# A change to a kernel

A Trainium2 kernel in Tile for eight cores. Each change is traced through the code before it is run; then its result is given, and at the end why.

## The inputs

From the reference program:

~~~python
kernel_name = 'mk_prb_d1_jaxref_r8_47fc06'
~~~

The reference program's inputs, by name, type and shape, before any split over the cores:

~~~text
L0_attn_hidden_states: bfloat16 [1, 1024, 256]
L0_attn_Wq_down: bfloat16 [64, 256]
L0_attn_bq_down: bfloat16 [64]
L0_attn_Wkv_down: bfloat16 [64, 256]
L0_attn_bkv_down: bfloat16 [64]
L0_attn_Wq_up: bfloat16 [128, 64]
L0_attn_bq_up: bfloat16 [128]
L0_attn_Wk_up: bfloat16 [128, 64]
L0_attn_bk_up: bfloat16 [128]
L0_attn_Wv_up: bfloat16 [256, 64]
L0_attn_bv_up: bfloat16 [256]
L0_attn_Wo: bfloat16 [256, 256]
L0_attn_bo: bfloat16 [256]
L0_ffn_router_w: bfloat16 [8, 256]
L0_ffn_gate_up_proj: bfloat16 [8, 256, 1024]
L0_ffn_down_proj: bfloat16 [8, 512, 256]
L0_ffn_shared_gate_w: bfloat16 [256, 512]
L0_ffn_shared_up_w: bfloat16 [256, 512]
L0_ffn_shared_down_w: bfloat16 [512, 256]
~~~

## The kernel

This version passes the check below. Lines that stand in the diff are not repeated here, as marked.

~~~python
import numpy as np
import ml_dtypes
from contextlib import ExitStack
import concourse.bass as bass
import concourse.tile as tile
from concourse import mybir
BF = mybir.dt.bfloat16
F32 = mybir.dt.float32
ALU = mybir.AluOpType
ACT = mybir.ActivationFunctionType
AX = mybir.AxisListType
ENG = mybir.EngineType
bf16 = ml_dtypes.bfloat16
P = 128
NT = 8
H = 256
CAP = 64
SHIFT = 40.0
def input_shard_spec():
# ... lines 20 to 40 stand in the diff
    tok = (np.arange(P)[None, :] * NT + np.arange(NT)[:, None]).astype(np.float64)
# ... lines 42 to 66 stand in the diff
    eio_d = nc.inline_tensor(np.tile(np.arange(8, dtype=np.float32), (P, 2)), name="eiota")
    hof_d = nc.inline_tensor(np.array([[0.0], [256.0]], np.float32), name="halfoff")
    with ExitStack() as st:
        sb = st.enter_context(tc.sbuf_pool(name="sb", bufs=1))
        wk = st.enter_context(tc.sbuf_pool(name="wk", bufs=2))
        pt_pool = st.enter_context(tc.sbuf_pool(name="ptp", bufs=8))
        sc_ps = st.enter_context(tc.psum_pool(name="scps", bufs=2))
        ms_ps = st.enter_context(tc.psum_pool(name="msps", bufs=2))
        av_ps = st.enter_context(tc.psum_pool(name="avps", bufs=1))
        fa_ps = st.enter_context(tc.psum_pool(name="faps", bufs=1))
        def T(shape, dt, name):
            return sb.tile(shape, dt, name=name)
        def ms(shape, dt, name):
            return ms_ps.tile(shape, dt, tag="ms", name=name)
        def flat(t):
            return t[:].rearrange("p a b -> p (a b)")
# ... lines 83 to 92 stand in the diff
        nhalf = T([P, 6], F32, "nhalf")
        dum = T([P, 2], F32, "dum")
        V.memset(warm[:], 0.0)
# ... lines 96 to 133 stand in the diff
        nc.sync.dma_start(out=wr[:], in_=ins["L0_ffn_router_w"][:, :])
        nc.sync.dma_start(out=cpc[:], in_=cpc_d[:, :])
        eiota = T([P, 2, 8], F32, "eiota_sb")
# ... lines 137 to 149 stand in the diff
        wo = T([P, 2, H], BF, "wo")
        bo = T([1, H], BF, "bo")
        for e in range(4):
            nc.sync.dma_start(
                out=wg[e][:],
                in_=ins["L0_ffn_gate_up_proj"].rearrange("e (c p) f -> p (e c) f", p=P)[
                    :, bass.ds(half * 8 + e * 2, 2), :
                ],
            )
        for e in range(4):
            nc.sync.dma_start(
                out=wd[e][:],
                in_=ins["L0_ffn_down_proj"].rearrange("e (c p) h -> p (e c) h", p=P)[
                    :, bass.ds(half * 16 + e * 4, 4), :
                ],
            )
            if e == 0:
# ... lines 167 to 178 stand in the diff
        st.enter_context(
            tc.manual_schedule(engines={ENG.PE, ENG.Activation, ENG.DVE, ENG.Pool})
        )
        wps = av_ps.tile([P, 512], F32, tag="av", name="wps")
        def dummy(n, cols=512):
            for _ in range(n):
                PE.matmul(wps[:, 0:cols], lhsT=warm[:, 0:128], rhs=warm[:, 0:cols], start=True, stop=True)
        def clear(ap, n):
            PE.matmul(
                ap, lhsT=warm[0:1, 0:128], rhs=warm[0:1, 0:n], start=True, stop=False,
                skip_group_check=True,
            )
        stats = T([P, 10, 6], F32, "stats")
        mv = T([P, 10, 2], F32, "mv")
        rstd = T([P, 10], F32, "rstd")
        xn = T([P, 10, H], BF, "xn")
        def src(t):
            return x_sb[:, t, :] if t < 8 else xm[:, t - 8, :]
        def stat(t):
            V.bn_stats(stats[:, t, :], src(t))
        def rs(t0, n):
            for t in range(t0, t0 + n):
                V.bn_aggr(mv[:, t, :], stats[:, t, :])
            V.tensor_scalar(rstd[:, t0 : t0 + n], mv[:, t0 : t0 + n, 1], 1e-5, None, ALU.add)
            G.tensor_tensor(rstd[:, t0 : t0 + n], rstd[:, t0 : t0 + n], nhalf[:, 0:n], ALU.pow)
        def norm(t):
# ... lines 205 to 299 stand in the diff
            for k in range(2):
                ck = 2 * p + k
                cs = slice(ck * 128, (ck + 1) * 128)
                for g in range(1 if ph == 0 else 2):
                    for j in range(2):
                        r = slice(32 * (hp * 2 + j), 32 * (hp * 2 + j) + 32)
                        if ph == 0:
                            PE.matmul(
                                sp[:, j, k * 256 : (k + 1) * 256], lhsT=kT[r, 0, cs],
                                rhs=q1[r].rearrange("p g q -> p (g q)"), start=True, stop=True,
                            )
                        else:
                            PE.matmul(
                                sp[:, j, k * 256 + g * 128 : k * 256 + (g + 1) * 128],
                                lhsT=kT[r, 1 + g, cs], rhs=q2[r, g, :], start=True, stop=True,
                            )
            pt = pt_pool.tile([P, 2, 2, 2, P], BF, name="pt")
            A.activation(
                pt[:].rearrange("p a b c d -> p (a b c d)"), sp[:].rearrange("p a b -> p (a b)"),
                ACT.Exp, scale=0.25, bias=-SHIFT,
            )
            return pt
        def avmm(i, pt, av):
            ph, p, hp = i // 8, (i % 8) // 2, i % 2
            for k in range(2):
                ck = 2 * p + k
                for j in range(2):
                    for g in range(2):
                        hh = g * 4 + hp * 2 + j
                        PE.matmul(
                            av[:, hh, :], lhsT=pt[:, j, k, g, :], rhs=vaug[:, ck, ph * 8 + hh, :],
                            start=False, stop=ck == 7, skip_group_check=True,
                        )
        an = T([P, 2, P], BF, "an")
        anT = T([P, 2, P], BF, "anT")
        def avnorm(ph, av):
            rc = wk.tile([P, 8], F32, name="rc")
            V.reciprocal(rc[:], av[:, :, 16])
            V.tensor_tensor(
# ... lines 339 to 452 stand in the diff
        for b in range(2):
            V.scalar_tensor_tensor(
                nl[:, b, :], lg[:, 2, :], mv[:, 8 + b, 0:1], lg[:, b, :], ALU.mult, ALU.subtract
            )
        mn = T([P, 2], F32, "mn")
        V.tensor_reduce(mn[:], nl[:], AX.X, ALU.min)
        rk = T([P, 2, 8], F32, "rk")
# ... lines 460 to 482 stand in the diff
        V.tensor_reduce(slot[:], rnk[:], AX.X, ALU.add)
        V.scalar_tensor_tensor(slot[:], idx[:], float(CAP), slot[:], ALU.mult, ALU.add)
        V.tensor_scalar(slot[:], slot[:], hof[:], None, ALU.subtract)
# ... lines 486 to 517 stand in the diff
                PE.matmul(
                    xep[:, c, :], lhsT=xs[:, b, c * 128 : (c + 1) * 128], rhs=p0[:, b, :],
                    start=b == 0, stop=b == 1,
                )
# ... lines 522 to 583 stand in the diff
        groups = [list(range(8))]
        with tc.collective(replica_groups=groups, shared_outs=[yall[:]], sems=1) as cc:
            inc = cc.remote_dma_broadcast_einops(
# ... lines 587 to 601 stand in the diff
        V.tensor_copy(bv[:], bvp[:])
        rowp = ms([1, H], F32, "rowp")
        PE.matmul(rowp[:], lhsT=ones[0:1, 0:1], rhs=bo[:], start=True, stop=False)
        for c in range(2):
            PE.matmul(rowp[:], lhsT=bv[:, c : c + 1], rhs=woT[:, c, :], start=False, stop=c == 1)
# ... lines 607 to 612 stand in the diff
        V.tensor_copy(anT[:, 1, :], atp[:])
        PE.matmul(fin, lhsT=anT[:, 1, :], rhs=woT[:, 1, :], start=False, stop=True, skip_group_check=True)
        xr = T([P, H], F32, "xr")
        V.tensor_tensor(xr[:].unsqueeze(1), yall[:, bass.ds(vpar, 1), :], xm[:, 0:1, :], ALU.add)
        res = T([P, H], BF, "res")
        V.tensor_tensor(res[:], fin, xr[:], ALU.add)
        gat = T([P, 8, H], BF, "gat")
        with tc.collective(replica_groups=groups, shared_outs=[gat[:]], sems=1) as cc:
            inc = cc.remote_dma_broadcast_einops(
                gat[:], res[:], remote_sem=cc.sems[0], repeat="R p f -> S p R f"
            )
            cc.wait_inc(cc.sems[0], inc, acquire=[gat[:]])
        nc.sync.dma_start(out=out[0].rearrange("(p t) h -> p t h", t=NT), in_=gat[:])
~~~

## The check

Each version is built for the chip and then run in the instruction-level simulator with its race detector on. The run must end, and the outputs must be finite and agree with the reference within bounds. A version can fail by a data race, a semaphore race, a deadlock, NaN or inf, wrong values, a read of memory that it has not written, or a refusal by the build. The simulator fills memory that was never written with NaN and refuses most reads of bytes that still belong to an earlier tile. Tile gives a tile its slot at its first write; tiles of one tag take their slots in the order in which the code first writes them, while other ready work may be reordered; a deadlock over slots is found when the kernel is built.

## Change 1, to the kernel above

~~~diff
--- before.py
+++ after.py
@@ -20,21 +20,8 @@
     return {}
 def _consts():
     ident = np.eye(P, dtype=np.float32)
-    sel = np.zeros((P, 5, P), np.float32)
-    for h in range(4):
-        for i in range(16):
-            a, b = 16 * h + i, 64 + 16 * h + i
-            ra, rb = 32 * h + i, 32 * h + 16 + i
-            sel[a, 0, ra] = 1
-            sel[b, 1, rb] = 1
-            sel[a, 2, ra] = sel[a, 2, rb] = 1
-            sel[b, 3, ra] = sel[b, 3, rb] = 1
-            sel[a, 4, ra] = 1
-            sel[b, 4, rb] = 1
     tri = np.triu(np.ones((P, P), np.float32), 1)
     iota = np.broadcast_to(np.arange(256, dtype=np.float32), (P, 256))
-    cpa = np.concatenate([ident, sel[:, 4]], 1).astype(bf16)
-    cpb = np.concatenate([sel[:, 0:4].reshape(P, 512)], 1).astype(bf16)
     cpc = np.concatenate([tri, iota], 1).astype(bf16)
     inv = 1.0 / 10000.0 ** (np.arange(0, 64, 2, dtype=np.float64) / 64)
     inv = np.concatenate([inv, inv])
@@ -42,25 +29,21 @@
     ang = tok[None] * inv[:, None, None]
     c, s = np.cos(ang), np.sin(ang)
     rk = np.zeros((P, 2, NT, P), np.float32)
-    rq = np.zeros((P, NT, 4, P), np.float32)
     for h in range(4):
         r = slice(32 * h, 32 * h + 16)
         r2 = slice(32 * h + 16, 32 * h + 32)
         d = slice(16 * h, 16 * h + 16)
         rk[r, 0], rk[r2, 0] = c[d], s[d]
         rk[r, 1], rk[r2, 1] = s[d], c[d]
-        rq[r, :, 0], rq[r2, :, 0] = c[d], -c[d]
-        rq[r, :, 2], rq[r2, :, 2] = -s[d], s[d]
-        rq[r, :, 1], rq[r2, :, 1] = s[d], s[d]
-        rq[r, :, 3], rq[r2, :, 3] = c[d], c[d]
-    return cpa, cpb, cpc, rk.astype(bf16), rq.astype(bf16)
+    ct, sn = c.transpose(2, 1, 0), s.transpose(2, 1, 0)
+    rq = np.stack([ct, sn, sn, ct], 2)
+    return ident.astype(bf16), cpc, rk.astype(bf16), np.ascontiguousarray(rq).astype(bf16)
 def kernel(tc, ins, outs):
     nc = tc.nc
     x_d = ins["L0_attn_hidden_states"]
     out = outs[0]
-    cpa_np, cpb_np, cpc_np, rk_np, rq_np = _consts()
-    cpa_d = nc.inline_tensor(cpa_np, name="cpa")
-    cpb_d = nc.inline_tensor(cpb_np, name="cpb")
+    id_np, cpc_np, rk_np, rq_np = _consts()
+    id_d = nc.inline_tensor(id_np, name="identc")
     cpc_d = nc.inline_tensor(cpc_np, name="cpc")
     rk_d = nc.inline_tensor(rk_np, name="ropek")
     rq_d = nc.inline_tensor(rq_np, name="ropeq")
@@ -83,10 +66,9 @@
         V, A, G, PE = nc.vector, nc.scalar, nc.gpsimd, nc.tensor
         xap = x_d[0].rearrange("(p t) h -> p t h", t=NT)
         x_sb = T([P, NT, H], BF, "x_sb")
-        cpa = T([P, 256], BF, "cpa_sb")
-        cpb = T([P, 512], BF, "cpb_sb")
+        identt = T([P, P], BF, "ident_sb")
+        ident = identt[:]
         cpc = T([P, 384], BF, "cpc_sb")
-        ident, ek = cpa[:, 0:128], cpa[:, 128:256]
         tri, iota = cpc[:, 0:128], cpc[:, 128:384]
         ones = T([P, P], BF, "ones")
         warm = T([P, 512], BF, "warm")
@@ -96,38 +78,38 @@
         V.memset(dum[:], 0.0)
         V.memset(nhalf[:], -0.5)
         V.memset(ones[:], 1.0)
+        qz = T([P, 2, 4, 2, 16], BF, "qz")
+        V.memset(qz[:], 0.0)
         wu = T([P, 4, 64], BF, "wu")
         wdn = T([64, 2, H], BF, "wdn")
-        A.dma_start(out=cpa[:], in_=cpa_d[:, :])
+        A.dma_start(out=wdn[:, 0, :], in_=ins["L0_attn_Wkv_down"][:, :])
         A.dma_start(out=x_sb[:, 0:2, :], in_=xap[:, 0:2, :])
-        A.dma_start(out=wu[:, 1, :], in_=ins["L0_attn_Wk_up"][:, :])
+        A.dma_start(out=wdn[:, 1, :], in_=ins["L0_attn_Wq_down"][:, :])
+        G.dma_start(out=identt[:], in_=id_d[:, :])
+        G.dma_start(out=wu[:, 0, :], in_=ins["L0_attn_Wk_up"][:, :])
+        G.dma_start(out=wu[:, 3, :], in_=ins["L0_attn_Wq_up"][:, :])
+        G.dma_start(out=wu[:, 1:3, :], in_=ins["L0_attn_Wv_up"].rearrange("(c p) l -> p c l", p=P))
         pid = nc.sync.partition_id()
         half = pid % 2
         par = (pid + 9 - half * 2) % 8
         xm = T([P, 2, H], BF, "xm")
         x_own = xm[:, 0, :]
         nc.sync.dma_start(out=xm[:, 0:1, :], in_=xap[:, bass.ds(pid, 1), :])
-        A.dma_start(out=wdn[:, 0, :], in_=ins["L0_attn_Wkv_down"][:, :])
         A.activation(dum[:, 1:2], dum[:, 0:1], ACT.Exp)
-        G.dma_start(out=cpb[:], in_=cpb_d[:, :])
-        G.dma_start(out=wu[:, 0, :], in_=ins["L0_attn_Wq_up"][:, :])
-        G.dma_start(out=wdn[:, 1, :], in_=ins["L0_attn_Wq_down"][:, :])
         vaug = T([P, NT, 16, 17], BF, "vaug")
         G.memset(vaug[:, :, :, 16:17], 1.0)
         nc.sync.dma_start(out=x_sb[:, 2:4, :], in_=xap[:, 2:4, :])
         nc.sync.dma_start(out=x_sb[:, 4:8, :], in_=xap[:, 4:8, :])
-        bup = T([P, 4], BF, "bup")
+        bur = T([1, 2, P], BF, "bur")
         bdn = T([64, 2], BF, "bdn")
-        nc.sync.dma_start(out=bup[:, 0:1], in_=ins["L0_attn_bq_up"][:].unsqueeze(1))
+        bup = T([P, 2], BF, "bup")
+        nc.sync.dma_start(out=bdn[:, 0:1], in_=ins["L0_attn_bkv_down"][:].unsqueeze(1))
         nc.sync.dma_start(out=bdn[:, 1:2], in_=ins["L0_attn_bq_down"][:].unsqueeze(1))
-        nc.sync.dma_start(out=bup[:, 1:2], in_=ins["L0_attn_bk_up"][:].unsqueeze(1))
-        nc.sync.dma_start(out=bdn[:, 0:1], in_=ins["L0_attn_bkv_down"][:].unsqueeze(1))
-        nc.sync.dma_start(
-            out=wu[:, 2:4, :], in_=ins["L0_attn_Wv_up"].rearrange("(c p) l -> p c l", p=P)
-        )
-        ropeq = T([P, 4, P], BF, "ropeq")
+        nc.sync.dma_start(out=bur[:, 0, :], in_=ins["L0_attn_bk_up"].rearrange("(o d) -> o d", o=1))
+        nc.sync.dma_start(out=bur[:, 1, :], in_=ins["L0_attn_bq_up"].rearrange("(o d) -> o d", o=1))
+        nc.sync.dma_start(out=xm[:, 1:2, :], in_=xap[:, bass.ds(par, 1), :])
+        ropeq = T([P, 4, 64], BF, "ropeq")
         nc.sync.dma_start(out=ropeq[:].unsqueeze(1), in_=rq_d[:, bass.ds(pid, 1), :, :])
-        nc.sync.dma_start(out=xm[:, 1:2, :], in_=xap[:, bass.ds(par, 1), :])
         rope = T([P, 2, NT * P], BF, "rope")
         nc.sync.dma_start(out=rope[:], in_=rk_d.rearrange("p a t q -> p a (t q)"))
         wr = T([8, H], BF, "wr")
@@ -137,13 +119,6 @@
         nc.sync.dma_start(out=flat(eiota), in_=eio_d[:, :])
         hof = T([P, 1], F32, "hof")
         nc.sync.dma_start(out=hof[:], in_=hof_d[bass.ds(half, 1), :].partition_broadcast(P))
-        wsg = T([P, 2, 2, 512], BF, "wsg")
-        nc.sync.dma_start(
-            out=wsg[:, :, 0, :], in_=ins["L0_ffn_shared_gate_w"].rearrange("(c p) f -> p c f", p=P)
-        )
-        nc.sync.dma_start(
-            out=wsg[:, :, 1, :], in_=ins["L0_ffn_shared_up_w"].rearrange("(c p) f -> p c f", p=P)
-        )
         wg = [T([P, 2, 1024], BF, f"wg{e}") for e in range(4)]
         wd = [T([P, 4, H], BF, f"wd{e}") for e in range(4)]
         wsd = T([P, 4, H], BF, "wsd")
@@ -167,12 +142,17 @@
                 nc.sync.dma_start(
                     out=wo[:], in_=ins["L0_attn_Wo"].rearrange("(c p) i -> p c i", p=P)
                 )
+        wsg = T([P, 2, 2, 512], BF, "wsg")
+        nc.sync.dma_start(
+            out=wsg[:, :, 0, :], in_=ins["L0_ffn_shared_gate_w"].rearrange("(c p) f -> p c f", p=P)
+        )
+        nc.sync.dma_start(
+            out=wsg[:, :, 1, :], in_=ins["L0_ffn_shared_up_w"].rearrange("(c p) f -> p c f", p=P)
+        )
         nc.sync.dma_start(
             out=wsd[:], in_=ins["L0_ffn_shared_down_w"].rearrange("(c p) h -> p c h", p=P)
         )
-        nc.sync.dma_start(
-            out=bup[:, 2:4], in_=ins["L0_attn_bv_up"].rearrange("(c p) -> p c", p=P)
-        )
+        nc.sync.dma_start(out=bup[:], in_=ins["L0_attn_bv_up"].rearrange("(c p) -> p c", p=P))
         nc.sync.dma_start(out=bo[:], in_=ins["L0_attn_bo"].rearrange("(o d) -> o d", o=1))
         vpid = nc.vector.partition_id()
         vpar = (vpid + 9 - (vpid % 2) * 2) % 8
@@ -205,95 +185,120 @@
             V.tensor_scalar(
                 xn[:, t, :], src(t), mv[:, t, 0:1], rstd[:, t : t + 1], ALU.subtract, ALU.mult
             )
-        wT = T([64, 2, 512], BF, "wT")
-        kE = T([P, 2, P], BF, "kE")
-        vE = T([P, 2, H], BF, "vE")
-        qE = T([P, 2, 512], BF, "qE")
-        bias = T([P, 5], F32, "bias")
+        wT = T([64, 512], BF, "wT")
+        wc = T([64, 2, H], BF, "wc")
+        wst = T([64, 2, 8], F32, "wst")
+        kvE = T([P, 2, 384], BF, "kvE")
+        qE = T([P, 2, P], BF, "qE")
+        bkq = T([P, 2, P], F32, "bkq")
         q1 = T([P, 2, P], BF, "q1")
         q2 = T([P, 2, P], BF, "q2")
-        xoT = T([P, 2, P], BF, "xoT")
-        xnT = T([P, NT, 2, P], BF, "xnT")
+        xrT = T([P, 2, 2, P], BF, "xrT")
+        xT = T([P, NT, 2, P], BF, "xT")
+        ktok = T([P, NT, P], BF, "ktok")
         kT = T([P, 3, NT * P], BF, "kT")
-        dummy(6)
-        stat(0)
-        stat(1)
-        rs(0, 2)
-        wtp = sc_ps.tile([P, 2, 512], F32, tag="sc", name="wtp")
-        PE.matmul(wtp[0:64, 1, 0:128], lhsT=wu[:, 1, :], rhs=ek, start=True, stop=True)
-        A.copy(wT[:, 1, 0:128], wtp[0:64, 1, 0:128])
-        stat(8)
-        rs(8, 1)
-        dummy(1)
-        kep = ms([P, 2, P], F32, "kep")
-        for c in range(2):
-            PE.matmul(
-                kep[:, c, :], lhsT=wdn[:, 0, c * 128 : (c + 1) * 128], rhs=wT[:, 1, 0:128],
-                start=True, stop=True,
-            )
-        A.copy(kE[:], kep[:])
-        PE.matmul(wtp[0:64, 0, :], lhsT=wu[:, 0, :], rhs=cpb[:], start=True, stop=True)
-        A.copy(wT[:, 0, :], wtp[0:64, 0, :])
-        stat(2)
-        norm(0)
-        norm(1)
-        norm(8)
-        stat(3)
-        rs(2, 2)
-        qep = sc_ps.tile([P, 2, 2, 256], F32, tag="sc", name="qep")
-        def qe(v):
-            for c in range(2):
-                PE.matmul(
-                    qep[:, v, c, :], lhsT=wdn[:, 1, c * 128 : (c + 1) * 128],
-                    rhs=wT[:, 0, v * 256 : (v + 1) * 256], start=True, stop=True,
-                )
-            A.copy(qE[:, :, v * 256 : (v + 1) * 256], qep[:, v])
+        def centre(k):
+            V.bn_stats(wst[:, k, 0:6], wdn[:, k, :])
+            V.bn_aggr(wst[:, k, 6:8], wst[:, k, 0:6])
+            V.tensor_scalar(wc[:, k, :], wdn[:, k, :], wst[:, k, 6:7], None, ALU.subtract)
         def transp(p):
             xp = ms([P, 2, 2, P], BF, "xp")
             for k in range(2):
                 for c in range(2):
-                    PE.transpose(xp[:, k, c, :], xn[:, 2 * p + k, c * 128 : (c + 1) * 128], ident)
+                    PE.transpose(xp[:, k, c, :], x_sb[:, 2 * p + k, c * 128 : (c + 1) * 128], ident)
             return xp
-        def kmm(p):
-            kp = ms([P, 256], F32, "kp")
+        def rawT(b, tile_):
             for c in range(2):
-                PE.matmul(
-                    kp[:], lhsT=kE[:, c, :], rhs=xnT[:, 2 * p : 2 * p + 2, c, :],
-                    start=c == 0, stop=c == 1,
-                )
-            return kp
-        qe(0)
-        xp = transp(0)
-        xop = fa_ps.tile([P, 2, P], BF, tag="fa", name="xop")
-        for c in range(2):
-            PE.transpose(xop[:, c, :], xn[:, 8, c * 128 : (c + 1) * 128], ident)
-        V.tensor_copy(xoT[:], xop[:])
-        A.copy(xnT[:, 0:2], xp[:])
-        bp = ms([P, 5], F32, "bp")
-        for k in range(5):
-            rows = wT[:, 0, k * 128 : (k + 1) * 128] if k < 4 else wT[:, 1, 0:128]
-            b = 0 if k < 4 else 1
+                PE.transpose(tile_[:, c, :], xm[:, b, c * 128 : (c + 1) * 128], ident)
+        dummy(6)
+        centre(0)
+        wtp = fa_ps.tile([64, 512], BF, tag="fa", name="wtp")
+        PE.transpose(wtp[:, 0:128], wu[:, 0, :], ident)
+        PE.transpose(wtp[:, 384:512], wu[:, 3, :], ident)
+        xp0 = transp(0)
+        PE.transpose(wtp[:, 128:256], wu[:, 1, :], ident)
+        PE.transpose(wtp[:, 256:384], wu[:, 2, :], ident)
+        stat(0)
+        stat(1)
+        rs(0, 2)
+        A.copy(wT[:], wtp[:])
+        A.copy(xT[:, 0:2], xp0[:])
+        centre(1)
+        stat(8)
+        rs(8, 1)
+        xop = ms([P, 2, P], BF, "xop")
+        rawT(0, xop)
+        V.tensor_copy(xrT[:, 0], xop[:])
+        cb = sc_ps.tile([P, 2, 512], F32, tag="sc", name="cb")
+        cb2 = sc_ps.tile([P, 2, 512], F32, tag="sc", name="cb2")
+        for c in range(2):
             PE.matmul(
-                bp[:, k : k + 1], lhsT=cpb[:, k * 128 : (k + 1) * 128] if k < 4 else ek,
-                rhs=bup[:, b : b + 1], start=True, stop=False,
-            )
-            PE.matmul(bp[:, k : k + 1], lhsT=rows, rhs=bdn[:, 1 - b : 2 - b], start=False, stop=True)
-        V.tensor_copy(bias[:], bp[:])
-        kp = kmm(0)
-        A.activation(kT[:, 0, 0:256], kp[:], ACT.Identity, bias=bias[:, 4:5])
-        qp = av_ps.tile([P, 4, P], F32, tag="av", name="qp")
-        def qmm(k):
+                cb[:, 0, c * 128 : (c + 1) * 128], lhsT=wc[:, 0, c * 128 : (c + 1) * 128],
+                rhs=wT[:, 0:128], start=True, stop=True,
+            )
+        for c in range(2):
+            PE.matmul(
+                cb[:, 1, c * 128 : (c + 1) * 128], lhsT=wc[:, 1, c * 128 : (c + 1) * 128],
+                rhs=wT[:, 384:512], start=True, stop=True,
+            )
+        for c in range(2):
+            PE.matmul(
+                cb2[:, 0, c * 256 : (c + 1) * 256], lhsT=wc[:, 0, c * 128 : (c + 1) * 128],
+                rhs=wT[:, 128:384], start=True, stop=True,
+            )
+        A.copy(kvE[:, :, 0:128], cb[:, 0, 0:256].rearrange("p (c k) -> p c k", c=2))
+        A.copy(qE[:], cb[:, 1, 0:256].rearrange("p (c k) -> p c k", c=2))
+        for k in range(2):
+            PE.matmul(
+                cb2[:, 1, k * 128 : (k + 1) * 128], lhsT=bdn[:, k : k + 1].broadcast_to([64, P]),
+                rhs=wT[:, 0:128] if k == 0 else wT[:, 384:512], start=True, stop=False,
+            )
+            PE.matmul(
+                cb2[:, 1, k * 128 : (k + 1) * 128], lhsT=ones[0:1, :], rhs=bur[:, k, :],
+                start=False, stop=True,
+            )
+        V.tensor_copy(bkq[:], cb2[:, 1, 0:256].rearrange("p (a b) -> p a b", a=2))
+        A.copy(kvE[:, :, 128:384], cb2[:, 0, :].rearrange("p (c k) -> p c k", c=2))
+        def kmm(t, dst, lo, hi):
             for c in range(2):
-                PE.matmul(
-                    qp[:, k, :], lhsT=qE[:, c, k * 128 : (k + 1) * 128], rhs=xoT[:, c, :],
-                    start=c == 0, stop=c == 1,
-                )
-        qmm(0)
-        qmm(1)
-        V.tensor_tensor(
-            q1[:], qp[:, 0:2, :], bias[:, 0:2].unsqueeze(2).broadcast_to([P, 2, P]), ALU.add
-        )
-        qe(1)
+                PE.matmul(dst, lhsT=xT[:, t, c, :], rhs=kvE[:, c, lo:hi], start=c == 0, stop=c == 1)
+        def kfin(t, src_ps):
+            V.scalar_tensor_tensor(
+                ktok[:, t, :].rearrange("p (h a i) -> p a h i", h=4, a=2),
+                src_ps.rearrange("p (a h i) -> p a h i", a=2, h=4), rstd[:, t : t + 1],
+                bkq[:, 0, :].rearrange("p (a h i) -> p a h i", a=2, h=4), ALU.mult, ALU.add,
+            )
+        def kback(p):
+            kp = ms([P, 256], BF, "kp")
+            for k in range(2):
+                PE.transpose(kp[:, k * 128 : (k + 1) * 128], ktok[:, 2 * p + k, :], ident)
+            V.tensor_copy(kT[:, 0, p * 256 : (p + 1) * 256], kp[:])
+        def vfin(t, src_ps):
+            V.tensor_scalar(
+                vaug[:, t, :, 0:16], src_ps.rearrange("p (h d) -> p h d", d=16),
+                rstd[:, t : t + 1], None, ALU.mult,
+            )
+        kp0 = ms([P, 2, P], F32, "kp0")
+        kmm(0, kp0[:, 0, :], 0, 128)
+        kmm(1, kp0[:, 1, :], 0, 128)
+        qp = fa_ps.tile([P, P], F32, tag="fa", name="qp")
+        for c in range(2):
+            PE.matmul(qp[:], lhsT=xrT[:, 0, c, :], rhs=qE[:, c, :], start=c == 0, stop=c == 1)
+        kfin(0, kp0[:, 0, :])
+        kfin(1, kp0[:, 1, :])
+        for ab in range(2):
+            V.scalar_tensor_tensor(
+                qz[:, ab, :, ab, :], qp[:, ab * 64 : (ab + 1) * 64].rearrange("p (h i) -> p h i", h=4),
+                rstd[:, 8:9], bkq[:, 1, ab * 64 : (ab + 1) * 64].rearrange("p (h i) -> p h i", h=4),
+                ALU.mult, ALU.add,
+            )
+        xp1 = transp(1)
+        A.copy(xT[:, 2:4], xp1[:])
+        kback(0)
+        qzp = fa_ps.tile([P, 2, P], BF, tag="fa", name="qzp")
+        for v in range(2):
+            PE.transpose(qzp[:, v, :], qz[:, v].rearrange("p h a i -> p (h a i)"), ident)
+        V.tensor_copy(q1[:], qzp[:])
         def scores(i):
             ph, p, hp = i // 8, (i % 8) // 2, i % 2
             sp = sc_ps.tile([P, 2, 512], F32, tag="sc", name="sp")
@@ -339,114 +344,112 @@
                 an[:, ph, :].rearrange("p (h d) -> p h d", d=16), av[:, :, 0:16],
                 rc[:].unsqueeze(2).broadcast_to([P, 8, 16]), ALU.mult,
             )
-        def kfinish(p):
-            xp = transp(p)
-            V.tensor_copy(xnT[:, 2 * p : 2 * p + 2], xp[:])
-            kp = kmm(p)
-            V.tensor_scalar(kT[:, 0, p * 256 : (p + 1) * 256], kp[:], bias[:, 4:5], None, ALU.add)
-        def vpair(p):
-            vp = ms([P, 2, H], F32, "vp")
-            for k in range(2):
-                for c in range(2):
-                    PE.matmul(
-                        vp[:, k, :], lhsT=xnT[:, 2 * p + k, c, :], rhs=vE[:, c, :],
-                        start=c == 0, stop=c == 1,
-                    )
-            V.tensor_copy(
-                vaug[:, 2 * p : 2 * p + 2, :, 0:16], vp[:].rearrange("p k (h d) -> p k h d", d=16)
-            )
+        def kv(t):
+            kvp = ms([P, 384], F32, "kvp")
+            kmm(t, kvp[:], 0, 384)
+            kfin(t, kvp[:, 0:128])
+            return kvp
         def krope(g, lo, hi):
             G.tensor_tensor(kT[:, 1 + g, lo:hi], kT[:, 0, lo:hi], rope[:, g, lo:hi], ALU.mult)
+        rt = T([P, 2, 4, 2, 16], BF, "rt")
+        ta = T([P, 2, 64], BF, "ta")
+        tb = T([P, 2, 64], BF, "tb")
+        def qrope():
+            for d, ab in ((ta, 0), (tb, 1)):
+                V.tensor_tensor(
+                    d[:].rearrange("p a (h i) -> p a h i", h=4),
+                    qz[:, ab, :, ab, :].unsqueeze(1).broadcast_to([P, 2, 4, 16]),
+                    ropeq[:, 2 * ab : 2 * ab + 2, :].rearrange("p a (h i) -> p a h i", h=4), ALU.mult,
+                )
+            def hv(t, k):
+                return t[:, k, :].rearrange("p (h i) -> p h i", h=4)
+            V.tensor_tensor(rt[:, 0, :, 0, :], hv(ta, 0), hv(tb, 0), ALU.subtract)
+            V.tensor_tensor(rt[:, 0, :, 1, :], hv(tb, 0), hv(ta, 0), ALU.subtract)
+            V.tensor_tensor(
+                rt[:, 1], hv(ta, 1).unsqueeze(2).broadcast_to([P, 4, 2, 16]),
+                hv(tb, 1).unsqueeze(2).broadcast_to([P, 4, 2, 16]), ALU.add,
+            )
+        def qback():
+            qrp = ms([P, 2, P], BF, "qrp")
+            for g in range(2):
+                PE.transpose(qrp[:, g, :], rt[:, g].rearrange("p h a i -> p (h a i)"), ident)
+            V.tensor_copy(q2[:], qrp[:])
         pts = {}
         pts[0] = scores(0)
         pts[1] = scores(1)
+        stat(2)
+        stat(3)
+        rs(2, 2)
+        vp0 = ms([P, 2, H], F32, "vp0")
+        kmm(0, vp0[:, 0, :], 128, 384)
+        kmm(1, vp0[:, 1, :], 128, 384)
         stat(4)
-        norm(2)
-        norm(3)
         stat(5)
         rs(4, 2)
-        kfinish(1)
+        vfin(0, vp0[:, 0, :])
+        vfin(1, vp0[:, 1, :])
+        kv2 = kv(2)
+        kv3 = kv(3)
+        vfin(2, kv2[:, 128:384])
+        kback(1)
+        vfin(3, kv3[:, 128:384])
         pts[2] = scores(2)
-        vtp = ms([64, 2, P], F32, "vtp")
-        for c in range(2):
-            PE.matmul(vtp[:, c, :], lhsT=wu[:, 2 + c, :], rhs=ident, start=True, stop=True)
-        norm(4)
-        norm(5)
-        V.tensor_copy(wT[:, 1, 128:384], flat(vtp))
+        xp = transp(2)
+        V.tensor_copy(xT[:, 4:6], xp[:])
         pts[3] = scores(3)
+        kv4 = kv(4)
+        kv5 = kv(5)
         stat(6)
-        kfinish(2)
-        vep = ms([P, 2, H], F32, "vep")
-        for c in range(2):
-            PE.matmul(
-                vep[:, c, :], lhsT=wdn[:, 0, c * 128 : (c + 1) * 128], rhs=wT[:, 1, 128:384],
-                start=True, stop=True,
-            )
         stat(7)
         rs(6, 2)
-        V.tensor_copy(vE[:], vep[:])
+        vfin(4, kv4[:, 128:384])
+        kback(2)
         krope(0, 0, 512)
         krope(1, 0, 512)
         fa = fa_ps.tile([P, 512], F32, tag="fa", name="fa")
         clear(fa[:], 512)
         fin = fa[:, 0:256]
         av1 = fa[:, 256:392].rearrange("p (h d) -> p h d", d=17)
+        vfin(5, kv5[:, 128:384])
         pts[4] = scores(4)
-        qmm(2)
-        qmm(3)
-        vpair(0)
-        norm(6)
-        norm(7)
-        pts[5] = scores(5)
+        xp = transp(3)
+        V.tensor_copy(xT[:, 6:8], xp[:])
         avmm(0, pts[0], av1)
         avmm(1, pts[1], av1)
-        kfinish(3)
+        pts[5] = scores(5)
+        kv6 = kv(6)
+        kv7 = kv(7)
+        avmm(2, pts[2], av1)
+        vfin(6, kv6[:, 128:384])
+        kback(3)
+        vfin(7, kv7[:, 128:384])
         krope(0, 512, 1024)
         krope(1, 512, 1024)
+        qrope()
         pts[6] = scores(6)
-        vpair(1)
-        ta = T([P, 2, P], BF, "ta")
-        tb = T([P, 2, P], BF, "tb")
-        for k, d in ((2, ta), (3, tb)):
-            V.scalar_tensor_tensor(
-                d[:], qp[:, k, :].unsqueeze(1).broadcast_to([P, 2, P]), bias[:, k : k + 1],
-                ropeq[:, (k - 2) * 2 : (k - 1) * 2, :], ALU.add, ALU.mult,
-            )
-        V.tensor_tensor(q2[:], ta[:], tb[:], ALU.add)
+        avmm(3, pts[3], av1)
+        qback()
         pts[7] = scores(7)
-        avmm(2, pts[2], av1)
-        avmm(3, pts[3], av1)
-        vpair(2)
+        avmm(4, pts[4], av1)
+        avmm(5, pts[5], av1)
         rtp = ms([P, 2, 8], BF, "rtp")
         for c in range(2):
             PE.transpose(rtp[:, c, :], wr[:, c * 128 : (c + 1) * 128], ident[0:8, 0:8])
         rT = T([P, 2, 8], BF, "rT")
         V.tensor_copy(rT[:], rtp[:])
-        xrp = ms([P, 2, 2, P], BF, "xrp")
-        for b in range(2):
-            for c in range(2):
-                PE.transpose(xrp[:, b, c, :], xm[:, b, c * 128 : (c + 1) * 128], ident)
-        xrT = T([P, 2, 2, P], BF, "xrT")
-        pts[8] = scores(8)
-        V.tensor_copy(xrT[:], xrp[:])
-        avmm(4, pts[4], av1)
-        avmm(5, pts[5], av1)
-        vpair(3)
+        xrp = ms([P, 2, P], BF, "xrp")
+        rawT(1, xrp)
+        V.tensor_copy(xrT[:, 1], xrp[:])
         stat(9)
         rs(9, 1)
+        pts[8] = scores(8)
         lgp = ms([P, 3, 8], F32, "lgp")
         for b in range(2):
             for c in range(2):
                 PE.matmul(lgp[:, b, :], lhsT=xrT[:, b, c, :], rhs=rT[:, c, :], start=c == 0, stop=c == 1)
         for c in range(2):
             PE.matmul(lgp[:, 2, :], lhsT=ones[:], rhs=rT[:, c, :], start=c == 0, stop=c == 1)
-        pts[9] = scores(9)
         avmm(6, pts[6], av1)
-        avmm(7, pts[7], av1)
-        ab = av_ps.tile([P, 512], F32, tag="av", name="ab")
-        clear(ab[:], 512)
-        yp = ab[:, 0:256]
-        av2 = ab[:, 256:392].rearrange("p (h d) -> p h d", d=17)
         lg = T([P, 3, 8], F32, "lg")
         V.tensor_copy(lg[:], lgp[:])
         nl = T([P, 2, 8], F32, "nl")
@@ -460,23 +463,26 @@
         V.tensor_tensor(rk[:], nl[:], mn[:].unsqueeze(2).broadcast_to([P, 2, 8]), ALU.is_gt)
         sco = T([P, 2], F32, "sco")
         V.tensor_tensor(sco[:], mn[:], rstd[:, 8:10], ALU.mult)
-        A.activation(sco[:], sco[:], ACT.Tanh, scale=-0.5)
         V.scalar_tensor_tensor(rk[:], rk[:], 100.0, eiota[:], ALU.mult, ALU.add)
         idx = T([P, 2], F32, "idx")
         V.tensor_reduce(idx[:], rk[:], AX.X, ALU.min)
         sel = T([P, 2, 8], BF, "sel")
         V.tensor_tensor(sel[:], eiota[:], idx[:].unsqueeze(2).broadcast_to([P, 2, 8]), ALU.is_equal)
+        norm(9)
+        norm(8)
+        pts[9] = scores(9)
+        A.activation(sco[:], sco[:], ACT.Tanh, scale=-0.5)
+        avmm(7, pts[7], av1)
+        ab = av_ps.tile([P, 512], F32, tag="av", name="ab")
+        clear(ab[:], 512)
+        yp = ab[:, 0:256]
+        av2 = ab[:, 256:392].rearrange("p (h d) -> p h d", d=17)
         cum = ms([P, 3, 8], F32, "cum")
         PE.matmul(cum[:, 0, :], lhsT=tri, rhs=sel[:, 0, :], start=True, stop=True)
         PE.matmul(cum[:, 1, :], lhsT=tri, rhs=sel[:, 1, :], start=True, stop=False)
         PE.matmul(cum[:, 1, :], lhsT=ones[:], rhs=sel[:, 0, :], start=False, stop=True)
         for b in range(2):
             PE.matmul(cum[:, 2, :], lhsT=ones[:], rhs=sel[:, b, :], start=b == 0, stop=b == 1)
-        norm(9)
-        V.tensor_scalar(sco[:], sco[:], 0.5, 0.5, ALU.mult, ALU.add)
-        xs = T([P, 2, H], BF, "xs")
-        for b in range(2):
-            V.tensor_scalar(xs[:, b, :], xn[:, 8 + b, :], sco[:, b : b + 1], None, ALU.mult)
         rnk = T([P, 2, 8], F32, "rnk")
         V.tensor_tensor(rnk[:], cum[:, 0:2, :], sel[:], ALU.mult)
         slot = T([P, 2], F32, "slot")
@@ -486,32 +492,21 @@
         p0 = T([P, 2, 256], BF, "p0")
         for b in range(2):
             V.tensor_scalar(p0[:, b, :], iota, slot[:, b : b + 1], None, ALU.is_equal)
+        V.tensor_scalar(sco[:], sco[:], 0.5, 0.5, ALU.mult, ALU.add)
+        xs = T([P, 2, H], BF, "xs")
+        for b in range(2):
+            V.tensor_scalar(xs[:, b, :], xn[:, 8 + b, :], sco[:, b : b + 1], None, ALU.mult)
         avnorm(0, av1)
-        def glu(h_out, g_ps, u_ps):
+        def glu(h_out, g_ps, u_ps, n, shp):
             th = wk.tile([P, 512], BF, name="th")
-            A.activation(th[:], g_ps, ACT.Tanh, scale=0.5)
             a = wk.tile([P, 512], BF, name="ga")
-            V.scalar_tensor_tensor(a[:], th[:], 1.0, g_ps, ALU.add, ALU.mult)
-            V.scalar_tensor_tensor(h_out, a[:], 0.5, u_ps, ALU.mult, ALU.mult)
+            def v(t):
+                return t[:, 0:n].rearrange("p (a b) -> p a b", b=shp)
+            A.activation(v(th), g_ps, ACT.Tanh, scale=0.5)
+            V.scalar_tensor_tensor(v(a), v(th), 1.0, g_ps, ALU.add, ALU.mult)
+            V.scalar_tensor_tensor(h_out, v(a), 0.5, u_ps, ALU.mult, ALU.mult)
         pts[10] = scores(10)
         avmm(8, pts[8], av2)
-        sgp = ms([P, 4, P], F32, "sgp")
-        sup = ms([P, 4, P], F32, "sup")
-        def shared(k, dst):
-            for f in range(4):
-                for c in range(2):
-                    PE.matmul(
-                        dst[:, f, :], lhsT=wsg[:, c, k, f * 128 : (f + 1) * 128], rhs=xoT[:, c, :],
-                        start=c == 0, stop=c == 1,
-                    )
-        shared(0, sgp)
-        pts[11] = scores(11)
-        avmm(9, pts[9], av2)
-        shared(1, sup)
-        hs = T([P, 4, P], BF, "hs")
-        glu(flat(hs), flat(sgp), flat(sup))
-        pts[12] = scores(12)
-        avmm(10, pts[10], av2)
         xep = ms([P, 2, 256], F32, "xep")
         for c in range(2):
             for b in range(2):
@@ -522,62 +517,62 @@
         xe = T([P, 2, 256], BF, "xe")
         V.tensor_copy(xe[:], xep[:])
         p0p = ms([P, 2, 2, P], BF, "p0p")
-        for s in range(2):
+        for sl in range(2):
             for b in range(2):
-                PE.transpose(p0p[:, s, b, :], p0[:, b, s * 128 : (s + 1) * 128], ident)
+                PE.transpose(p0p[:, sl, b, :], p0[:, b, sl * 128 : (sl + 1) * 128], ident)
         p0T = T([P, 2, 2, P], BF, "p0T")
         V.tensor_copy(p0T[:], p0p[:])
+        hr = T([P, 4, 256], BF, "hr")
+        def gate_up(e):
+            gu = ms([P, 2, 4, CAP], F32, "gu")
+            for k in range(2):
+                for f in range(4):
+                    for c in range(2):
+                        f0 = k * 512 + f * 128
+                        PE.matmul(
+                            gu[:, k, f, :], lhsT=wg[e][:, c, f0 : f0 + 128],
+                            rhs=xe[:, c, e * CAP : (e + 1) * CAP], start=c == 0, stop=c == 1,
+                            skip_group_check=True,
+                        )
+            glu(hr[:, :, e * CAP : (e + 1) * CAP], gu[:, 0], gu[:, 1], 4 * CAP, CAP)
+        pts[11] = scores(11)
+        avmm(9, pts[9], av2)
+        gate_up(0)
+        pts[12] = scores(12)
+        avmm(10, pts[10], av2)
+        gate_up(1)
         pts[13] = scores(13)
         avmm(11, pts[11], av2)
-        hr = T([P, 4, 256], BF, "hr")
-        def gate_up(fh):
-            gp = ms([P, 2, 256], F32, "gp")
-            up = ms([P, 2, 256], F32, "up")
-            for e in range(4):
-                for k, dst in ((0, gp), (1, up)):
-                    for f in range(2):
-                        f0 = k * 512 + (fh * 2 + f) * 128
-                        for c in range(2):
-                            PE.matmul(
-                                dst[:, f, e * CAP : (e + 1) * CAP], lhsT=wg[e][:, c, f0 : f0 + 128],
-                                rhs=xe[:, c, e * CAP : (e + 1) * CAP], start=c == 0, stop=c == 1,
-                                skip_group_check=True,
-                            )
-            return gp, up
-        gp, up = gate_up(0)
-        pts[14] = scores(14)
-        avmm(12, pts[12], av2)
-        glu(hr[:, 0:2, :].rearrange("p a b -> p (a b)"), flat(gp), flat(up))
-        pts[15] = scores(15)
-        avmm(13, pts[13], av2)
-        gp, up = gate_up(1)
-        glu(hr[:, 2:4, :].rearrange("p a b -> p (a b)"), flat(gp), flat(up))
-        avmm(14, pts[14], av2)
+        gate_up(2)
         atp = ms([P, P], BF, "atp")
         PE.transpose(atp[:], an[:, 0, :], ident)
         V.tensor_copy(anT[:, 0, :], atp[:])
+        pts[14] = scores(14)
+        avmm(12, pts[12], av2)
+        gate_up(3)
+        pts[15] = scores(15)
+        avmm(13, pts[13], av2)
+        avmm(14, pts[14], av2)
         woT = T([P, 2, H], BF, "woT")
         wop = ms([P, 2, H], BF, "wop")
         for c in range(2):
             for o in range(2):
                 PE.transpose(wop[:, c, o * 128 : (o + 1) * 128], wo[:, o, c * 128 : (c + 1) * 128], ident)
         V.tensor_copy(woT[:], wop[:])
-        avmm(15, pts[15], av2)
         ypp = ms([P, 2, H], F32, "ypp")
-        for s in range(2):
+        y = T([P, 2, H], BF, "y")
+        for sl in range(2):
             for f in range(4):
                 for e in range(2):
-                    ee = 2 * s + e
+                    ee = 2 * sl + e
                     PE.matmul(
-                        ypp[64 * e : 64 * e + 64, s, :], lhsT=hr[:, f, ee * CAP : (ee + 1) * CAP],
+                        ypp[64 * e : 64 * e + 64, sl, :], lhsT=hr[:, f, ee * CAP : (ee + 1) * CAP],
                         rhs=wd[ee][:, f, :], start=f == 0, stop=f == 3, skip_group_check=True,
                         tile_position=(0, 64 * e),
                     )
-        avnorm(1, av2)
-        y = T([P, 2, H], BF, "y")
         V.tensor_copy(y[:], ypp[:])
-        for s in range(2):
-            PE.matmul(yp, lhsT=p0T[:, s, 1, :], rhs=y[:, s, :], start=False, stop=s == 1, skip_group_check=True)
+        for sl in range(2):
+            PE.matmul(yp, lhsT=p0T[:, sl, 1, :], rhs=y[:, sl, :], start=False, stop=sl == 1, skip_group_check=True)
         ysend = T([P, H], BF, "ysend")
         V.tensor_copy(ysend[:], yp)
         yall = T([P, 8, H], BF, "yall")
@@ -587,15 +582,31 @@
                 yall[:], ysend[:], remote_sem=cc.sems[0], repeat="R p f -> S p R f"
             )
             cc.wait_inc(cc.sems[0], inc, acquire=[yall[:]])
-        for f in range(4):
-            PE.matmul(fin, lhsT=hs[:, f, :], rhs=wsd[:, f, :], start=False, stop=False, skip_group_check=True)
-        for s in range(2):
-            PE.matmul(fin, lhsT=p0T[:, s, 0, :], rhs=y[:, s, :], start=False, stop=False, skip_group_check=True)
+        avmm(15, pts[15], av2)
+        xop = ms([P, 2, P], BF, "xop")
+        for c in range(2):
+            PE.transpose(xop[:, c, :], xn[:, 8, c * 128 : (c + 1) * 128], ident)
+        xoT = T([P, 2, P], BF, "xoT")
+        V.tensor_copy(xoT[:], xop[:])
+        avnorm(1, av2)
+        sgp = ms([P, 4, P], F32, "sgp")
+        sup = ms([P, 4, P], F32, "sup")
+        for k, dst in ((0, sgp), (1, sup)):
+            for f in range(4):
+                for c in range(2):
+                    PE.matmul(
+                        dst[:, f, :], lhsT=wsg[:, c, k, f * 128 : (f + 1) * 128], rhs=xoT[:, c, :],
+                        start=c == 0, stop=c == 1,
+                    )
+        hs = T([P, 4, P], BF, "hs")
+        glu(hs[:], sgp[:], sup[:], 512, P)
+        for sl in range(2):
+            PE.matmul(fin, lhsT=p0T[:, sl, 0, :], rhs=y[:, sl, :], start=False, stop=False, skip_group_check=True)
         bvp = ms([P, 2], F32, "bvp")
         for c in range(2):
-            PE.matmul(bvp[:, c : c + 1], lhsT=ident, rhs=bup[:, 2 + c : 3 + c], start=True, stop=False)
+            PE.matmul(bvp[:, c : c + 1], lhsT=ident, rhs=bup[:, c : c + 1], start=True, stop=False)
             PE.matmul(
-                bvp[:, c : c + 1], lhsT=wT[:, 1, 128 + c * 128 : 256 + c * 128], rhs=bdn[:, 0:1],
+                bvp[:, c : c + 1], lhsT=wT[:, 128 + c * 128 : 256 + c * 128], rhs=bdn[:, 0:1],
                 start=False, stop=True,
             )
         bv = T([P, 2], BF, "bv")
@@ -607,6 +618,8 @@
         row = T([1, H], BF, "row")
         V.tensor_copy(row[:], rowp[:])
         PE.matmul(fin, lhsT=ones[0:1, :], rhs=row[:], start=False, stop=False, skip_group_check=True)
+        for f in range(4):
+            PE.matmul(fin, lhsT=hs[:, f, :], rhs=wsd[:, f, :], start=False, stop=False, skip_group_check=True)
         PE.matmul(fin, lhsT=anT[:, 0, :], rhs=woT[:, 0, :], start=False, stop=False, skip_group_check=True)
         atp = ms([P, P], BF, "atp")
         PE.transpose(atp[:], an[:, 1, :], ident)
~~~

### Trace

1. Hunks in the diff's order.
 - `_consts`: selector matrices go; `rq` becomes [P, NT, 4, 64]; `identt` replaces `cpa`/`cpb`.
 - Loads: new `qz`, `bur`; `wu` re-indexed (0 = Wk, 1:3 = Wv, 3 = Wq); `bup` is [P, 2]; `ropeq` is [P, 4, 64]; `wsg` loads later.
 - Projection: `centre`, `wc`, `wst`, `kvE`, `qE`, `bkq`, `ktok`; PSUM tags "fa" (`wtp`, `qp`, `qzp`), "sc" (`cb`, `cb2`), "ms".
 - Attention loop: `kv`, `kfin`, `kback`, `vfin`, `qrope`, `qback`; tag "ms".
 - Router: `norm(9)`, `norm(8)` and the Tanh on `sco` move.
 - FFN: `glu` gets `n, shp`; `gate_up(e)` uses one `gu`; the shared expert moves behind the first collective.
 - Tail: `avmm(15)`, `xop`, `xoT`, `hs` follow the collective; `bvp` reads `wT[:, 128 + ...]`.

2. Is folding the mean into the weights sound? `centre(k)` subtracts each row's mean over 256 columns. The sum of (W - mean W)·x equals W·(x - mean x), so raw `x_sb` transposes suffice, with `rstd` applied afterwards. `kfin`, `vfin` and the `qz` writes all multiply by `rstd`, the last with `rstd[:, 8:9]`, the own block. `wst[:, k, 0:6]` and `6:8` fit in 8 columns.

3. Weight indices. `wtp[:, 0:128]` comes from `wu[:, 0]` (Wk), 128:384 from `wu[:, 1]` and `wu[:, 2]` (Wv), 384:512 from `wu[:, 3]` (Wq). All 512 columns are written before `A.copy(wT[:], wtp[:])`. `cb[:, 0]` pairs Wkv_down with 0:128, `cb[:, 1]` pairs Wq_down with 384:512, `cb2[:, 0]` pairs Wkv_down with 128:384. `bdn` column 0 is bkv_down and column 1 bq_down, matching k = 0 and 1 in the `bkq` matmuls; `bur` has k then q. The tail's `wT[:, 128 + c * 128 : ...]` is Wv. The indices agree.

4. Feature order. `kfin` reads column 64a+16h+i and writes 32h+16a+i, as the removed `ra, rb` placed them. `qz[:, ab, :, ab, :]` puts half ab into variant ab, and `V.memset(qz[:], 0.0)` covers the other half, so the transposes in `qzp` read no unwritten byte. For h = 3, i = 15, a = 1, the source is 127 and the target 127.

5. Does the new query rope equal the old one? `c` is [64, NT, P]; `transpose(2, 1, 0)` gives [P, NT, 64], and the stack order is c, s, s, c. Then `ta` = (a·c, a·s) and `tb` = (b·s, b·c). The code forms ac-bs in the first half, bs-ac in the second, and as+bc in both halves of `rt[:, 1]`. The old table had c, -c with -s, s, then s, s with c, c: the same values. The DMA slice [P, 1, 4, 64] fits `ropeq[:].unsqueeze(1)`.

6. PSUM size: sc is 2×2 banks, ms 2, av 1, fa 1, eight in all. `kvp` is 384×4 = 1536 B; `gu` is 2×4×64×4 = 2048 B; `wtp` is 1024 B. Each is at most one bank.

7. Do "first" flags in a shared bank erase an open group? The Trainium skill's PSUM page says a first matmul clears the bits of the whole bank on its quadrants. In `cb2[:, 1]`, k = 0 finishes both matmuls before k = 1 starts. In `kp0`, `kmm(0)` ends before `kmm(1)`. In `gu`, the c loop is innermost, so each 64-column group finishes first. `ypp` interleaves e = 0 and 1 on partitions 0–63 and 64–127, different quadrants. `fa` and `ab` use `clear` and then `start=False`; no other first matmul targets them.

8. Can the two ms slots deadlock? First writes, in order: xp0, xop, kp0, xp1, kback(0), vp0, kv2, kv3, kback(1). kback(1) needs `vfin(2, ...)`, which stands before it on VectorE and waits for kv2's matmuls, already issued. xp for transp(2) takes the slot that kback(1)'s copy frees, printed before it. The middle trip: kv4, kv5, kback(2) after vfin(4), xp after kback(2)'s copy. Last: kv6, kv7, kback(3) after vfin(6), qrp after kback(3)'s copy. Every slot's last reader precedes the next writer, so no cycle forms.

9. Later ms order: rtp s0, xrp s1, lgp s0, cum s1, xep s0, p0p s1, gu0 s0, gu1 s1, gu2 s0, atp s1, gu3 s0, wop s1, ypp s0, xop s1, sgp s0, sup s1, bvp s0, rowp s1, atp s0. `glu` follows each `gu` at once. sgp and sup are both held until `glu(hs[:], ...)`, which needs nothing from bvp.

10. Other pools. "fa": `qp` waits for `A.copy(wT[:], wtp[:])`; `qzp` for the two `qz` writes; `fa` for the `q1` copy, all earlier in code. "av": only `wps` precedes `ab`, with its last printed use in `dummy(6)`. "sc": cb and cb2 are released by copies printed before `scores(0)`. pt has 8 slots: `scores(8)` reuses that of pts[0], read by `avmm(0, ...)` before `scores(5)`; scores(15) needs avmm(7), earlier.

11. Are values ready before reading? `scores(2)` (chunks 2, 3) follows `kback(1)`; `scores(4)` follows kback(2); `scores(6)` follows kback(3); `scores(8)` follows both kropes and `qback()`. avmm(0) follows vfin(0) and vfin(1); avmm(6) follows vfin(7). `kv(4)` uses rstd 4, set by `rs(4, 2)` earlier. `xs` reads xn 8 and 9 after both norms, and `sco` after Tanh.

12. Does `avmm(15)` behind the collective collide with `ysend`'s read of the same bank `ab`? Tile's same-bank tracking orders that pair; columns 0:256 and 256:392 are disjoint. `avnorm(1, av2)` follows avmm(15).

13. Operand legality. The `bdn` broadcast has stationary step 0 within the 64 partitions, inside the column-step range the Trainium skill gives for fast loading. Transposes write bf16 into bf16 tiles in even unit-step runs. VectorE instructions reading PSUM have one PSUM tensor: `kfin` takes `bkq` from SBUF, and `glu` pairs `th` or `a` in SBUF with `gu`. In `krope` and the pow GpSimd touches only SBUF. `glu` views [P, 4, 64] match `hr[:, :, e * CAP : ...]`; the shared call has [P, 4, 128] on all sides.

14. Names: the loop variable `ab` at kernel level is replaced by the later `ab` tile before use, and `qrope`'s `ab` is local. `xrT` is allocated once, with halves 0 and 1 written before the router matmuls. No dangling `cpb`, `ek` or `bias` use is printed.

15. Weighing: no fault followed. The riskiest access is the step-0 stationary `bdn[:, k : k + 1].broadcast_to([64, P])`, closed by its step lying in the legal range; next is the slot reuse of step 8, closed by each `vfin` or copy that frees a slot preceding the next writer. Bf16 rounding of centred weights is a small remaining risk. The forecast is a pass.

Verdict before the run: it passes the check (chance of passing: 82 in 100).

### Result

The version was refused by the build.

~~~text
AssertionError: scalar_tensor_tensor: out lowers to [[1024, 128], [16, 2], [32, 4], [1, 16]], which has 3 free dimensions of more than one element; the compiler back end takes at most two besides the partition dimension (contiguous dimensions merge: slice or rearrange the operand so that they do, or issue one scalar_tensor_tensor per outer index) (the compiler back end: "ScalarTensorTensor instruction requires 2D or 3D inputs")
~~~

## Trying a fix

The message names a `scalar_tensor_tensor` whose output keeps three free dimensions: [16, 2], [32, 4], [1, 16], where two are the most. This is `kfin`, added by change 1. Its output views `ktok[:, t, :]` as "p (h a i) -> p a h i": a steps 16 over 2, h steps 32 over 4, i steps 1 over 16. In the order a, h, i no neighbouring pair merges, because h spans 128 elements while a steps 16, and i ends after 16 while h steps 32. The PSUM and `bkq` inputs are contiguous, so the output alone is refused. A repair can give each instruction one a. Splitting inside `kfin` covers all eight token tiles and keeps the layout that `kback` reads. The `qz` writes already fix a and leave [32, 4], [1, 16]; the outputs in `glu` have two or fewer.

~~~diff
--- before.py
+++ after.py
@@ -264,9 +264,13 @@
                 PE.matmul(dst, lhsT=xT[:, t, c, :], rhs=kvE[:, c, lo:hi], start=c == 0, stop=c == 1)
         def kfin(t, src_ps):
-            V.scalar_tensor_tensor(
-                ktok[:, t, :].rearrange("p (h a i) -> p a h i", h=4, a=2),
-                src_ps.rearrange("p (a h i) -> p a h i", a=2, h=4), rstd[:, t : t + 1],
-                bkq[:, 0, :].rearrange("p (a h i) -> p a h i", a=2, h=4), ALU.mult, ALU.add,
-            )
+            kd = ktok[:, t, :].rearrange("p (h a i) -> p h a i", h=4, a=2)
+            for a in range(2):
+                V.scalar_tensor_tensor(
+                    kd[:, :, a, :],
+                    src_ps[:, a * 64 : (a + 1) * 64].rearrange("p (h i) -> p h i", h=4),
+                    rstd[:, t : t + 1],
+                    bkq[:, 0, a * 64 : (a + 1) * 64].rearrange("p (h i) -> p h i", h=4),
+                    ALU.mult, ALU.add,
+                )
         def kback(p):
             kp = ms([P, 256], BF, "kp")
~~~

Each half now writes [32, 4], [1, 16] from 64 contiguous columns, the form of the `qz` writes, and both halves fill all 128 columns of `ktok`. VectorE gains eight instructions but no new tile or slot order. The remaining risk is a fault hidden behind the early refusal: `qrope` gives `tensor_tensor` inputs with three free dimensions, such as [0, 2], [32, 4], [1, 16], which its three-dimensional patterns should hold. A pass is more likely than not. Chance of passing: 77 in 100.

The patched version passed the check.

The run confirms that `kfin` was the only thing the check refused: with one instruction per `a` the version builds, runs and agrees with the reference, though it was not run on a chip. The patch cures the fault for the check and keeps the whole change; its price is a second VectorE instruction per token tile. Permuting the Wk columns of `wT` and the bias in `bur` is another place to mend.

## Why change 1 failed

The deciding rule is the builder's, given by the message: a `scalar_tensor_tensor` operand may keep at most two free dimensions of more than one element once contiguous ones are merged. Before the change the selector matmuls placed the features, so no vector instruction had to permute them: the key projection went to `kT[:, 0, ...]` as contiguous columns, and the only `scalar_tensor_tensor` of the old query path wrote the contiguous `ta` and `tb`.

On a chip. The build refuses this version, so no program exists and nothing reaches a chip.

The trace in hindsight. Step 13 went wrong. It tested `kfin` only for the number of PSUM inputs ("`kfin` takes `bkq` from SBUF") and so took a rearranged view for a legal output of `scalar_tensor_tensor`. Step 4 already had the deciding arithmetic, source 64a+16h+i and target 32h+16a+i; what was missing was to write the target as [step, count] pairs and to know the builder's limit.

The limit belongs to the instruction: the patched version still gives `tensor_tensor` in `qrope` an input of three unmerged free dimensions, and it passes. Step 15 ranked the step-0 `bdn` broadcast as riskiest, though the patched version keeps it. It also closed that risk on a wrong ground: the column-step range cited in step 13 is a condition for fast weight load, not a "legal range" for the operand. The permutation of step 4 holds, and so does step 8's finding that no cycle forms.

To carry over. When a change gives `scalar_tensor_tensor` a rearranged, sliced or broadcast operand, write each operand as [step, count] pairs, merge the contiguous ones, and check that at most two free dimensions of more than one element remain.
